# A change to a kernel

A Trainium2 kernel in Tile for eight cores. Each change is traced through the code before it is run; then its result is given, and at the end why.

## The inputs

From the reference program:

~~~python
kernel_name = 'mk_prb_d1_jaxref_r4_b81d77'
~~~

The reference program's inputs, by name, type and shape, before any split over the cores:

~~~text
L0_attn_tokens: bfloat16 [16, 512, 256]
L0_attn_Wqg: bfloat16 [256, 1280]
L0_attn_Wkv: bfloat16 [256, 1280]
L0_attn_Wout: bfloat16 [1024, 256]
L0_ffn_router_weight: bfloat16 [16, 256]
L0_ffn_e_bias: bfloat16 [16]
L0_ffn_gate_w: bfloat16 [16, 128, 256]
L0_ffn_up_w: bfloat16 [16, 128, 256]
L0_ffn_down_w: bfloat16 [16, 256, 128]
L0_ffn_sh_gate_w: bfloat16 [256, 256]
L0_ffn_sh_up_w: bfloat16 [256, 256]
L0_ffn_sh_down_w: bfloat16 [256, 256]
~~~

## The kernel

This version passes the check below.

~~~python
import numpy as np
import concourse.bass as bass
import concourse.tile as tile
from concourse import mybir
from concourse.kernels.custom_comms.mesh import tile_mesh_allgather_device
BF = mybir.dt.bfloat16
F32 = mybir.dt.float32
ALU = mybir.AluOpType
AF = mybir.ActivationFunctionType
AX = mybir.AxisListType
def input_shard_spec():
    return {"L0_attn_tokens": (("core_a", "core_b", "hbm"), None, None)}
def _consts():
    c = np.zeros((128, 128 + 32 + 2 + 2 + 16 + 128), np.float32)
    c[:, :128] = np.eye(128)
    for p in range(128):
        hh = p // 16
        par, s = hh % 2, hh // 2
        for m in range(2):
            c[p, 128 + 16 * m + 8 * par + 4 * m + s] = 1.0
        c[p, 160 + p // 64] = 1.0
        c[p, 162 + par] = 1.0
    for g in range(4):
        for h in range(4):
            c[:, 164 + 4 * g + h] = 1.0 if h < g else 0.0
    c[:, 180:308] = 1.0
    c[:, 180:308:16] = 0.0
    return c
def kernel(tc, ins, outs):
    nc = tc.nc
    x = ins["L0_attn_tokens"]
    Wqg = ins["L0_attn_Wqg"]
    Wkv = ins["L0_attn_Wkv"]
    Wout = ins["L0_attn_Wout"]
    out = outs[0]
    V, S, P, T = nc.vector, nc.scalar, nc.gpsimd, nc.tensor
    NB, TB, NT = 2, 4, 8
    NE = 18
    ctab = nc.inline_tensor(_consts())
    fT_dram = nc.dram_tensor("fT_dram", [NB, 2, 8, 512], BF)
    cT_dram = nc.dram_tensor("cT_dram", [16, 1024], BF)
    import contextlib
    with contextlib.ExitStack() as ctx:
        def pool(name, bufs, **k):
            return ctx.enter_context(tc.tile_pool(name=name, bufs=bufs, **k))
        cp = pool("const", 1)
        wp = pool("w", 1)
        pp = pool("work", 2)
        ps_sim = pool("pssim", 2, space=bass.MemoryType.PSUM)
        ps_gu = pool("psgu", 2, space=bass.MemoryType.PSUM)
        ps_ag = pool("psag", 1, space=bass.MemoryType.PSUM)
        ps_ac = pool("psac", 1, space=bass.MemoryType.PSUM)
        x_sb = cp.tile([128, NT, 256], BF, name="x_sb")
        xv = x.rearrange("b (t p) c -> p (b t) c", p=128)
        cst = cp.tile([128, 308], F32, name="cst")
        wqg = pp.tile([128, 2, 16, 80], BF, name="wqg", tag="vs")
        wkv = wp.tile([128, 2, 16, 80], BF, name="wkv")
        bias_bc = cp.tile([128, 16], BF, name="bias_bc")
        nc.sync.dma_start(out=x_sb[:, 0:2, :], in_=xv[:, 0:2, :])
        nc.scalar.dma_start(out=x_sb[:, 2:4, :], in_=xv[:, 2:4, :])
        nc.sync.dma_start(out=cst[:], in_=ctab[:, :])
        nc.gpsimd.dma_start(out=wkv[:], in_=Wkv.rearrange("(k p) (h d) -> p k h d", p=128, d=80))
        nc.gpsimd.dma_start(out=wqg[:], in_=Wqg.rearrange("(k p) (h d) -> p k h d", p=128, d=80))
        nc.sync.dma_start(out=x_sb[:, 4:8, :], in_=xv[:, 4:8, :])
        nc.sync.dma_start(out=bias_bc[:], in_=ins["L0_ffn_e_bias"][:].partition_broadcast(128))
        rwT = cp.tile([128, 2, 16], BF, name="rwT")
        nc.sync.dma_start_transpose(rwT[:], ins["L0_ffn_router_weight"][:, :])
        xraw = pp.tile([128, 2, 1024], BF, name="xraw", tag="fbc")
        nc.sync.dma_start_transpose(xraw[:], x.rearrange("b n c -> (b n) c"))
        gT = wp.tile([128, 2, NE * 128], BF, name="gT")
        uT = wp.tile([128, 2, NE * 128], BF, name="uT")
        dT = wp.tile([128, NE, 256], BF, name="dT")
        gw = ins["L0_ffn_gate_w"].rearrange("e i h -> (e i) h")
        uw = ins["L0_ffn_up_w"].rearrange("e i h -> (e i) h")
        dw = ins["L0_ffn_down_w"].rearrange("e h i -> (e h) i")
        nc.sync.dma_start_transpose(gT[:, :, 2048:2304], ins["L0_ffn_sh_gate_w"][:, :])
        nc.sync.dma_start_transpose(uT[:, :, 2048:2304], ins["L0_ffn_sh_up_w"][:, :])
        nc.sync.dma_start_transpose(gT[:, :, 0:2048], gw)
        nc.sync.dma_start_transpose(uT[:, :, 0:2048], uw)
        nc.sync.dma_start_transpose(dT[:, 0:16, :].rearrange("p e h -> p (e h)"), dw)
        nc.sync.dma_start_transpose(dT[:, 16:18, :], ins["L0_ffn_sh_down_w"][:, :])
        wo = wp.tile([128, 8, 256], BF, name="wo")
        wov = Wout.rearrange("(i c par d) n -> c par d i n", c=2, par=2, d=64)
        for c in range(2):
            for par in range(2):
                nc.sync.dma_start(out=wo[64 * c:64 * c + 64, 4 * par:4 * par + 4, :], in_=wov[c, par])
        warm = cp.tile([128, 1], F32, name="warm")
        V.memset(warm[:], 0.0)
        S.activation(warm[:], warm[:], AF.Silu)
        ident = cp.tile([128, 128], BF, name="ident")
        V.tensor_copy(ident[:], cst[:, 0:128])
        sel = cp.tile([128, 34], BF, name="sel")
        V.tensor_copy(sel[:], cst[:, 128:162])
        ones = cp.tile([128, 128], BF, name="ones")
        V.memset(ones[:], 1.0)
        mask = [cst[:, 162:163], cst[:, 163:164]]
        tri = cst[:, 164:180]
        scan0 = cst[:, 180:308]
        wq = cp.tile([128, 2, 256], BF, name="wq")
        wk = cp.tile([128, 2, 256], BF, name="wk")
        wg = wp.tile([128, 2, 2, 512], BF, name="wg")
        for k in range(2):
            P.tensor_copy(wq[:, k, :].rearrange("p (h d) -> p h d", d=16), wqg[:, k, :, 0:16])
            P.tensor_copy(wk[:, k, :].rearrange("p (h d) -> p h d", d=16), wkv[:, k, :, 0:16])
            for par in range(2):
                P.tensor_copy(wg[:, k, par, :].rearrange("p (h d) -> p h d", d=64), wqg[:, k, par::2, 16:80])
        I32 = mybir.dt.int32
        def rsqrt(y, xin, n):
            t = pp.tile([128, n], F32, name="nt%d" % n)
            V.tensor_scalar(t[:].bitcast(I32), xin.bitcast(I32), 1, None, ALU.arith_shift_right)
            V.tensor_scalar(y.bitcast(I32), t[:].bitcast(I32), -1.0, 1597463007.0, ALU.mult, ALU.add)
            for _ in range(2):
                V.tensor_tensor(t[:], y, y, ALU.mult)
                V.scalar_tensor_tensor(t[:], t[:], -0.5, xin, ALU.mult, ALU.mult)
                V.scalar_tensor_tensor(y, t[:], 1.5, y, ALU.add, ALU.mult)
        mv = cp.tile([128, NT, 2], F32, name="mv")
        rstd = cp.tile([128, NT], F32, name="rstd")
        vare = cp.tile([128, NT], F32, name="vare")
        xnT = cp.tile([128, 2, 1024], BF, name="xnT")
        for b in range(NB):
            ts4 = slice(4 * b, 4 * b + 4)
            for t in range(4 * b, 4 * b + 4):
                st = pp.tile([128, 6], F32, name="st")
                V.bn_stats(st[:], x_sb[:, t, :])
                V.bn_aggr(mv[:, t, :], st[:])
            V.tensor_scalar(vare[:, ts4], mv[:, ts4, 1], 1e-5, None, ALU.add)
            rsqrt(rstd[:, ts4], vare[:, ts4], 4)
            for t in range(4 * b, 4 * b + 4):
                xn = pp.tile([128, 256], BF, name="xn")
                V.tensor_scalar(xn[:], x_sb[:, t, :], mv[:, t, 0:1], rstd[:, t:t + 1], ALU.subtract, ALU.mult)
                pt = ps_gu.tile([128, 2, 128], BF, name="pt", tag="gu")
                for k in range(2):
                    T.transpose(pt[:, k, :], xn[:, k * 128:(k + 1) * 128], ident[:])
                S.copy(xnT[:, :, t * 128:(t + 1) * 128], pt[:])
        def router():
            lg = ps_gu.tile([128, NT + 1, 16], F32, name="lg", tag="gu")
            for t in range(NT):
                for k in range(2):
                    T.matmul(lg[:, t, :], xraw[:, k, t * 128:(t + 1) * 128], rwT[:, k, :], start=(k == 0), stop=(k == 1))
            for k in range(2):
                T.matmul(lg[:, NT, :], ones[:], rwT[:, k, :], start=(k == 0), stop=(k == 1))
            n = [0]
            def r3(a, b_=16):
                n[0] += 1
                return cp.tile([128, NT, a, b_] if b_ != 16 else [128, NT, a], F32, name="rt%d" % n[0])
            lgs = cp.tile([128, NT + 1, 16], F32, name="lgs")
            V.tensor_copy(lgs[:], lg[:])
            a0 = r3(16)
            V.tensor_tensor(a0[:], mv[:, :, 0:1].broadcast_to([128, NT, 16]), lgs[:, NT:NT + 1, :].broadcast_to([128, NT, 16]), ALU.mult)
            V.tensor_tensor(a0[:], lgs[:, 0:NT, :], a0[:], ALU.subtract)
            V.tensor_tensor(a0[:], a0[:], rstd[:].unsqueeze(2).broadcast_to([128, NT, 16]), ALU.mult)
            th = r3(16)
            S.activation(th[:], a0[:], AF.Tanh, scale=0.5)
            sc = r3(16)
            V.tensor_scalar(sc[:], th[:], 0.5, 0.5, ALU.mult, ALU.add)
            sb_ = r3(16)
            V.tensor_tensor(sb_[:], sc[:], bias_bc[:].unsqueeze(1).broadcast_to([128, NT, 16]), ALU.add)
            s4 = sb_[:].rearrange("p t (g e) -> p t g e", e=4)
            mx, mn = r3(4, 2), r3(4, 2)
            V.tensor_tensor(mx[:], s4[:, :, :, 0:2], s4[:, :, :, 2:4], ALU.max)
            V.tensor_tensor(mn[:], s4[:, :, :, 0:2], s4[:, :, :, 2:4], ALU.min)
            t1, t2, t3 = r3(4, 1), r3(4, 1), r3(4, 1)
            V.tensor_tensor(t1[:], mx[:, :, :, 0:1], mx[:, :, :, 1:2], ALU.max)
            V.tensor_tensor(t2[:], mx[:, :, :, 0:1], mx[:, :, :, 1:2], ALU.min)
            V.tensor_tensor(t3[:], mn[:, :, :, 0:1], mn[:, :, :, 1:2], ALU.max)
            V.tensor_tensor(t2[:], t2[:], t3[:], ALU.max)
            V.tensor_tensor(t1[:], t1[:], t2[:], ALU.add)
            gs = t1[:].rearrange("p t g o -> p t (g o)")
            ga = gs.unsqueeze(2).broadcast_to([128, NT, 4, 4])
            gb = gs.unsqueeze(3).broadcast_to([128, NT, 4, 4])
            gt, ge = r3(4, 4), r3(4, 4)
            V.tensor_tensor(gt[:], ga, gb, ALU.is_gt)
            V.tensor_tensor(ge[:], ga, gb, ALU.is_equal)
            V.tensor_tensor(ge[:].rearrange("p t g h -> p t (g h)"), ge[:].rearrange("p t g h -> p t (g h)"), tri.unsqueeze(1).broadcast_to([128, NT, 16]), ALU.mult)
            V.tensor_tensor(gt[:], gt[:], ge[:], ALU.add)
            rk = r3(4, 1)
            V.tensor_reduce(rk[:].rearrange("p t g o -> p (t g o)"), gt[:].rearrange("p t g h -> p (t g) h"), AX.X, ALU.add)
            V.tensor_scalar(rk[:], rk[:], 1.5, None, ALU.is_lt)
            ms = r3(16)
            V.tensor_tensor(ms[:].rearrange("p t (g e) -> p t g e", e=4), s4, rk[:].broadcast_to([128, NT, 4, 4]), ALU.mult)
            m8 = r3(8)
            for t in range(NT):
                V.max(m8[:, t, :], ms[:, t, :])
            thr = m8[:, :, 3:4].broadcast_to([128, NT, 16])
            sg, se = r3(16), r3(16)
            V.tensor_tensor(sg[:], ms[:], thr, ALU.is_gt)
            V.tensor_tensor(se[:], ms[:], thr, ALU.is_equal)
            need = cp.tile([128, NT], F32, name="need")
            V.tensor_reduce(need[:], sg[:], AX.X, ALU.add)
            V.tensor_scalar(need[:], need[:], -1.0, 4.5, ALU.mult, ALU.add)
            pe = r3(16)
            V.tensor_tensor_scan(pe[:].rearrange("p t e -> p (t e)"), scan0, se[:].rearrange("p t e -> p (t e)"), 0.0, ALU.mult, ALU.add)
            V.tensor_tensor(pe[:], pe[:], need[:].unsqueeze(2).broadcast_to([128, NT, 16]), ALU.is_lt)
            V.tensor_tensor(se[:], se[:], pe[:], ALU.mult)
            V.tensor_tensor(sg[:], sg[:], se[:], ALU.add)
            V.tensor_tensor(sc[:], sc[:], sg[:], ALU.mult)
            sm = cp.tile([128, NT], F32, name="sm")
            V.tensor_reduce(sm[:], sc[:], AX.X, ALU.add)
            V.tensor_scalar(sm[:], sm[:], 1e-20, None, ALU.add)
            V.reciprocal(sm[:], sm[:])
            V.tensor_scalar(sm[:], sm[:], 2.5, None, ALU.mult)
            cb = cp.tile([128, NT, 16], BF, name="cb")
            V.tensor_tensor(cb[:], sc[:], sm[:].unsqueeze(2).broadcast_to([128, NT, 16]), ALU.mult)
            cT = ps_gu.tile([16, 1024], BF, name="cT", tag="gu")
            for t in range(NT):
                T.transpose(cT[:, t * 128:(t + 1) * 128], cb[:, t, :], ident[:])
            cTs = cp.tile([16, 1024], BF, name="cTs")
            V.tensor_copy(cTs[:], cT[:])
            nc.sync.dma_start(out=cT_dram[:, :], in_=cTs[:])
        rr = [0]
        def evac(out_, in_):
            rr[0] += 1
            if rr[0] % 2:
                S.copy(out_, in_)
            else:
                V.tensor_copy(out_, in_)
        st_ = {}
        def proj_qk(b):
            cols = slice(512 * b, 512 * b + 512)
            qT = pp.tile([128, 2, 512], BF, name="qT")
            kT = [pp.tile([128, 2, 512], BF, name="kT%d" % i) for i in range(2)]
            qsq = pp.tile([128, 2, 512], BF, name="qsq", bufs=1)
            ksq = pp.tile([128, 2, 512], BF, name="ksq", bufs=1)
            for m in range(2):
                pk = ps_sim.tile([128, 2, 512], F32, name="pk", tag="sim")
                for w, i in ((wq, 0), (wk, 1)):
                    for k in range(2):
                        T.matmul(pk[:, i, :], w[:, k, m * 128:(m + 1) * 128], xnT[:, k, cols], start=(k == 0), stop=(k == 1))
                S.copy(qT[:, m, :], pk[:, 0, :])
                S.activation(ksq[:, m, :], pk[:, 1, :], AF.Square)
                V.tensor_scalar(kT[0][:, m, :], pk[:, 1, :], mask[0], None, ALU.mult)
                V.tensor_scalar(kT[1][:, m, :], pk[:, 1, :], mask[1], None, ALU.mult)
                P.tensor_tensor(qsq[:, m, :], qT[:, m, :], qT[:, m, :], ALU.mult)
            ss = ps_gu.tile([128, 2, TB, 16], F32, name="ss", tag="gu")
            for i, sq in ((0, qsq), (1, ksq)):
                for t in range(TB):
                    for m in range(2):
                        T.matmul(ss[:, i, t, :], sq[:, m, t * 128:(t + 1) * 128], sel[:, 16 * m:16 * m + 16], start=(m == 0), stop=(m == 1))
            nrm = pp.tile([128, 3, TB * 16], F32, name="nrm")
            V.tensor_copy(nrm[:, 0:2, :], ss[:].rearrange("p i t h -> p i (t h)"))
            st_[b] = dict(qT=qT, kT=kT, nrm=nrm)
        def proj_v(b):
            vs = pp.tile([128, TB, 1024], BF, name="vs")
            nrm = st_[b]["nrm"]
            vrs = []
            for t in range(TB):
                toks = slice(512 * b + 128 * t, 512 * b + 128 * t + 128)
                pv = ps_sim.tile([128, 2, 512], F32, name="pv", tag="sim")
                for par in range(2):
                    for k in range(2):
                        T.matmul(pv[:, par, :], xnT[:, k, toks], wkv[:, k, par::2, 16:80], start=(k == 0), stop=(k == 1))
                vr = pp.tile([128, 1024], BF, name="vr", tag="at", bufs=10)
                S.copy(vr[:], pv[:].rearrange("p a d -> p (a d)"))
                vq = pp.tile([128, 16, 64], BF, name="vq", tag="at", bufs=10)
                V.tensor_tensor(vq[:].rearrange("p h d -> p (h d)"), vr[:], vr[:], ALU.mult)
                V.tensor_reduce(nrm[:, 2, 16 * t:16 * t + 16], vq[:], AX.X, ALU.add)
                vrs.append(vr)
            V.tensor_scalar(nrm[:], nrm[:], 1e-24, None, ALU.max)
            ry = pp.tile([128, 3, TB * 16], F32, name="ry")
            rsqrt(ry[:].rearrange("p i n -> p (i n)"), nrm[:].rearrange("p i n -> p (i n)"), 192)
            rr2 = pp.tile([128, 2, TB * 16], F32, name="rr2")
            V.tensor_tensor(rr2[:], ry[:, 0:2, :], ry[:, 0:2, :], ALU.mult)
            V.tensor_tensor(ry[:, 2, :], ry[:, 2, :], rr2[:, 1, :], ALU.mult)
            for t in range(TB):
                V.tensor_tensor(vs[:, t, :].rearrange("p (h d) -> p h d", d=64), vrs[t][:].rearrange("p (h d) -> p h d", d=64),
                                ry[:, 2, 16 * t:16 * t + 16].unsqueeze(2).broadcast_to([128, 16, 64]), ALU.mult)
            st_[b]["vs"] = vs
            st_[b]["sq"] = rr2[:, 0, :].rearrange("p (t h) -> p t h", h=16)
        def proj_g(b, pr):
            cols = slice(512 * b, 512 * b + 512)
            par, i = pr // 4, pr % 4
            pg = ps_gu.tile([128, 512], F32, name="pg", tag="gu")
            for k in range(2):
                T.matmul(pg[:], wg[:, k, par, 128 * i:128 * i + 128], xnT[:, k, cols], start=(k == 0), stop=(k == 1))
            sl = pp.tile([128, 512], BF, name="sl")
            S.activation(sl[:], pg[:], AF.Silu)
            G = pp.tile([128, 512], BF, name="G", bufs=3)
            S.activation(G[:], sl[:], AF.Tanh)
            return G
        hs = {}
        late = []
        cbc = {}
        def moe(b, e):
            cols = slice(512 * b, 512 * b + 512)
            if e < 16 and e % 2 == 0:
                cb4 = pp.tile([128, 2, 512], BF, name="cb4", bufs=3)
                nc.sync.dma_start(out=cb4[:], in_=cT_dram[e:e + 2, cols].partition_broadcast(128))
                cbc[b] = cb4
            pgu = [ps_gu.tile([128, 512], F32, name="pgu", tag="gu") for _ in range(2)]
            for w, p_ in ((gT, pgu[0]), (uT, pgu[1])):
                for k in range(2):
                    T.matmul(p_[:], w[:, k, e * 128:(e + 1) * 128], xnT[:, k, cols], start=(k == 0), stop=(k == 1))
            sg = pp.tile([128, 512], BF, name="sgm")
            S.activation(sg[:], pgu[0][:], AF.Silu)
            h = pp.tile([128, 512], BF, name="h", bufs=20)
            if e < 16:
                tt = pp.tile([128, 512], BF, name="tt")
                V.tensor_tensor(tt[:], pgu[1][:], sg[:], ALU.mult)
                late.append(P.tensor_tensor(h[:], tt[:], cbc[b][:, e % 2, :], ALU.mult))
            else:
                V.tensor_tensor(h[:], pgu[1][:], sg[:], ALU.mult)
            hs[b, e] = h
        kinds = "CBBCBCBBCB"
        kc = [0]
        def attn_par(b, par, fill):
            s = st_[b]
            qT, kT, vs = s["qT"], s["kT"][par], s["vs"]
            if par == 0:
                s["o1"] = pp.tile([128, 8, 512], BF, name="o1", bufs=1)
            o1 = s["o1"]
            rsq = pp.tile([128, 4, 512], BF, name="rsq", bufs=1)
            for m in range(2):
                at = {}
                for j in range(TB):
                    for a in range(2):
                        pst = ps_sim.tile([128, 2, 512], F32, name="pst", tag="sim")
                        for c in range(2):
                            r = slice(32 * (2 * a + c), 32 * (2 * a + c) + 32)
                            T.matmul(pst[:, c, :], kT[r, m, j * 128:(j + 1) * 128], qT[r, m, :], start=True, stop=True)
                        A_ = pp.tile([128, 2, 512], BF, name="at", tag="at", bufs=10)
                        kind = kinds[kc[0] % len(kinds)]
                        kc[0] += 1
                        rl = pp.tile([128, 2, 512], BF, name="rl", bufs=4)
                        if kind in "AD":
                            V.tensor_scalar(rl[:], pst[:], 0.0, None, ALU.max)
                        else:
                            S.activation(rl[:], pst[:], AF.Relu)
                        (V if kind in "AB" else P).tensor_tensor(A_[:], rl[:], rl[:], ALU.mult)
                        at[j, a] = A_
                    fill()
                for a in range(2):
                    pr = 4 * par + 2 * m + a
                    G = proj_g(b, pr)
                    pa = ps_ag.tile([128, 512], F32, name="pa")
                    for j in range(TB):
                        for c in range(2):
                            T.matmul(pa[64 * c:64 * c + 64, :], vs[:, j, (2 * pr + c) * 64:(2 * pr + c) * 64 + 64], at[j, a][:, c, :],
                                     start=(j == 0), stop=(j == TB - 1))
                    S.activation(rsq[:, 2 * m + a, :], pa[:], AF.Square)
                    V.tensor_tensor(o1[:, pr, :], pa[:], G[:], ALU.mult)
            sr = ps_gu.tile([128, TB, 4, 2], F32, name="sr", tag="gu")
            for t in range(TB):
                for i in range(4):
                    T.matmul(sr[:, t, i, :], rsq[:, i, t * 128:(t + 1) * 128], sel[:, 32:34], start=True, stop=True)
            sq = s["sq"][:, :, 8 * par:8 * par + 8]
            n0 = pp.tile([128, TB, 8], F32, name="n0")
            V.tensor_scalar(n0[:], sr[:].rearrange("p t i c -> p t (i c)"), 1e-37, None, ALU.max)
            y_ = pp.tile([128, TB, 8], F32, name="y_")
            rsqrt(y_[:].rearrange("p t i -> p (t i)"), n0[:].rearrange("p t i -> p (t i)"), 32)
            V.tensor_tensor(n0[:], n0[:], y_[:], ALU.mult)
            V.tensor_tensor(n0[:], n0[:], sq, ALU.mult)
            tn = pp.tile([128, TB, 8], F32, name="tn")
            S.activation(tn[:], n0[:], AF.Tanh)
            V.scalar_tensor_tensor(y_[:], sq, 1e12, y_[:], ALU.mult, ALU.min)
            Fb = pp.tile([128, TB, 8], BF, name="Fb")
            V.tensor_tensor(Fb[:], y_[:], tn[:], ALU.mult)
            fT = ps_gu.tile([8, 512], BF, name="fT", tag="gu")
            for t in range(TB):
                T.transpose(fT[:, t * 128:(t + 1) * 128], Fb[:, t, :], ident[:])
            fTs = pp.tile([8, 512], BF, name="fTs")
            V.tensor_copy(fTs[:], fT[:])
            nc.sync.dma_start(out=fT_dram[b, par], in_=fTs[:])
            fbc = pp.tile([128, 4, 512], BF, name="fbc", tag="fbc")
            for c in range(2):
                nc.sync.dma_start(out=fbc[64 * c:64 * c + 64, :, :], in_=fT_dram[b, par, c::2, :].partition_broadcast(64))
            for i in range(4):
                (V if i % 2 else P).tensor_tensor(o1[:, 4 * par + i, :], o1[:, 4 * par + i, :], fbc[:, i, :], ALU.mult)
        fin = {}
        def down(b, t):
            if t == 0:
                fin[b] = cp.tile([128, TB, 256], BF, name="fin%d" % b)
            pc = ps_ac.tile([128, 256], F32, name="pc")
            tk = slice(t * 128, t * 128 + 128)
            for e in range(NE):
                T.matmul(pc[:], hs[b, e][:, tk], dT[:, e, :], start=(e == 0), stop=False)
            for i in range(8):
                T.matmul(pc[:], st_[b]["o1"][:, i, tk], wo[:, i, :], start=False, stop=(i == 7))
            V.tensor_tensor(fin[b][:, t, :], pc[:], x_sb[:, 4 * b + t, :], ALU.add)
        gat = nc.dram_tensor("gat", [8, 128, TB * 256], BF)
        ev = [pp.tile([128, 8, 256], BF, name="ev1", bufs=4) for _ in range(TB)]
        ov = out.rearrange("(r b) (t p) c -> b p r t c", b=NB, p=128)
        def send(cc, sem, dst, src):
            inc = cc.remote_dma_broadcast_einops(dst, src, remote_sem=sem, repeat="R p f -> S p R f")
            cc.wait_inc(sem, inc, acquire=[dst])
        proj_qk(0)
        proj_v(0)
        todo = [(b, e) for b in range(NB) for e in [16, 17] + list(range(16))]
        def fill():
            if todo:
                moe(*todo.pop(0))
        fill()
        fill()
        router()
        attn_par(0, 0, fill)
        proj_qk(1)
        proj_v(1)
        attn_par(0, 1, fill)
        while todo and todo[0][0] == 0:
            fill()
        with tc.collective(replica_groups=[list(range(8))], shared_outs=[gat[:, :, :]] + [e_[:] for e_ in ev], sems=1 + TB) as cc:
            tc.add_manual_dep(cc.barrier_signals[0], late[12].ins.name, mybir.DependencyInfo(mybir.DependencyClass.NoSync, mybir.DependencyReason.DATA), reason="late entry")
            for t in range(TB):
                down(0, t)
            inc = cc.remote_dma_broadcast_einops(gat[:, :, :], fin[0][:].rearrange("p t c -> p (t c)"), remote_sem=cc.sems[0], repeat="R p f -> S R p f")
            cc.wait_inc(cc.sems[0], inc, acquire=[gat[:, :, :]])
            for r in range(8):
                nc.sync.dma_start(out=ov[0, :, r, :, :], in_=gat[r].rearrange("p (t c) -> p t c", c=256))
            attn_par(1, 0, fill)
            attn_par(1, 1, fill)
            while todo:
                fill()
            for t in range(TB):
                down(1, t)
                send(cc, cc.sems[1 + t], ev[t][:], fin[1][:, t, :])
                nc.sync.dma_start(out=ov[1, :, :, t, :], in_=ev[t][:])
~~~

## The check

Each version is built for the chip and then run in the instruction-level simulator with its race detector on. The run must end, and the outputs must be finite and agree with the reference within bounds. A version can fail by a data race, a semaphore race, a deadlock, NaN or inf, wrong values, a read of memory that it has not written, or a refusal by the build. The simulator fills memory that was never written with NaN and refuses most reads of bytes that still belong to an earlier tile. Tile gives a tile its slot at its first write; tiles of one tag take their slots in the order in which the code first writes them, while other ready work may be reordered; a deadlock over slots is found when the kernel is built.

## Change 1, to the kernel above

~~~diff
--- before.py
+++ after.py
@@ -1,3 +1,4 @@
+import ml_dtypes
 import numpy as np
 import concourse.bass as bass
 import concourse.tile as tile
@@ -11,7 +12,8 @@
 def input_shard_spec():
     return {"L0_attn_tokens": (("core_a", "core_b", "hbm"), None, None)}
 def _consts():
-    c = np.zeros((128, 128 + 32 + 2 + 2 + 16 + 128), np.float32)
+    c = np.zeros((128, 674), np.float32)
+    f = np.zeros((128, 146), np.float32)
     c[:, :128] = np.eye(128)
     for p in range(128):
         hh = p // 16
@@ -19,13 +21,16 @@
         for m in range(2):
             c[p, 128 + 16 * m + 8 * par + 4 * m + s] = 1.0
         c[p, 160 + p // 64] = 1.0
-        c[p, 162 + par] = 1.0
+        f[p, par] = 1.0
     for g in range(4):
         for h in range(4):
-            c[:, 164 + 4 * g + h] = 1.0 if h < g else 0.0
-    c[:, 180:308] = 1.0
-    c[:, 180:308:16] = 0.0
-    return c
+            f[:, 2 + 4 * g + h] = 1.0 if h < g else 0.0
+    f[:, 18:146] = 1.0
+    f[:, 18:146:16] = 0.0
+    for i in range(4):
+        for p in range(128):
+            c[2 * i + p // 64, 162 + 128 * i + p] = 1.0
+    return c.astype(ml_dtypes.bfloat16), f
 def kernel(tc, ins, outs):
     nc = tc.nc
     x = ins["L0_attn_tokens"]
@@ -36,7 +41,9 @@
     V, S, P, T = nc.vector, nc.scalar, nc.gpsimd, nc.tensor
     NB, TB, NT = 2, 4, 8
     NE = 18
-    ctab = nc.inline_tensor(_consts())
+    cc_, ff_ = _consts()
+    ctab = nc.inline_tensor(cc_, name="ctab")
+    ftab = nc.inline_tensor(ff_, name="ftab")
     fT_dram = nc.dram_tensor("fT_dram", [NB, 2, 8, 512], BF)
     cT_dram = nc.dram_tensor("cT_dram", [16, 1024], BF)
     import contextlib
@@ -50,22 +57,35 @@
         ps_gu = pool("psgu", 2, space=bass.MemoryType.PSUM)
         ps_ag = pool("psag", 1, space=bass.MemoryType.PSUM)
         ps_ac = pool("psac", 1, space=bass.MemoryType.PSUM)
+        bank = ps_ac.tile([128, 512], F32, name="bank")
+        def small(shape, dtype):
+            ap = bank[0:shape[0], 256:512]
+            if dtype == BF:
+                ap = ap.bitcast(BF)
+            ap = ap[:, 0:int(np.prod(shape[1:]))]
+            if len(shape) == 3:
+                ap = ap.rearrange("p (a b) -> p a b", b=shape[2])
+            elif len(shape) == 4:
+                ap = ap.rearrange("p (a b c) -> p a b c", b=shape[2], c=shape[3])
+            return ap
         x_sb = cp.tile([128, NT, 256], BF, name="x_sb")
         xv = x.rearrange("b (t p) c -> p (b t) c", p=128)
-        cst = cp.tile([128, 308], F32, name="cst")
+        cst = cp.tile([128, 674], BF, name="cst")
+        fst = cp.tile([128, 146], F32, name="fst")
         wqg = pp.tile([128, 2, 16, 80], BF, name="wqg", tag="vs")
-        wkv = wp.tile([128, 2, 16, 80], BF, name="wkv")
+        wkv = pp.tile([128, 2, 16, 80], BF, name="wkv", tag="evk", bufs=1)
         bias_bc = cp.tile([128, 16], BF, name="bias_bc")
         nc.sync.dma_start(out=x_sb[:, 0:2, :], in_=xv[:, 0:2, :])
         nc.scalar.dma_start(out=x_sb[:, 2:4, :], in_=xv[:, 2:4, :])
         nc.sync.dma_start(out=cst[:], in_=ctab[:, :])
+        nc.sync.dma_start(out=fst[:], in_=ftab[:, :])
         nc.gpsimd.dma_start(out=wkv[:], in_=Wkv.rearrange("(k p) (h d) -> p k h d", p=128, d=80))
         nc.gpsimd.dma_start(out=wqg[:], in_=Wqg.rearrange("(k p) (h d) -> p k h d", p=128, d=80))
         nc.sync.dma_start(out=x_sb[:, 4:8, :], in_=xv[:, 4:8, :])
         nc.sync.dma_start(out=bias_bc[:], in_=ins["L0_ffn_e_bias"][:].partition_broadcast(128))
         rwT = cp.tile([128, 2, 16], BF, name="rwT")
         nc.sync.dma_start_transpose(rwT[:], ins["L0_ffn_router_weight"][:, :])
-        xraw = pp.tile([128, 2, 1024], BF, name="xraw", tag="fbc")
+        xraw = pp.tile([128, 2, 1024], BF, name="xraw", tag="fbc", bufs=1)
         nc.sync.dma_start_transpose(xraw[:], x.rearrange("b n c -> (b n) c"))
         gT = wp.tile([128, 2, NE * 128], BF, name="gT")
         uT = wp.tile([128, 2, NE * 128], BF, name="uT")
@@ -87,15 +107,14 @@
         warm = cp.tile([128, 1], F32, name="warm")
         V.memset(warm[:], 0.0)
         S.activation(warm[:], warm[:], AF.Silu)
-        ident = cp.tile([128, 128], BF, name="ident")
-        V.tensor_copy(ident[:], cst[:, 0:128])
-        sel = cp.tile([128, 34], BF, name="sel")
-        V.tensor_copy(sel[:], cst[:, 128:162])
+        ident = cst[:, 0:128]
+        sel = cst[:, 128:162]
         ones = cp.tile([128, 128], BF, name="ones")
         V.memset(ones[:], 1.0)
-        mask = [cst[:, 162:163], cst[:, 163:164]]
-        tri = cst[:, 164:180]
-        scan0 = cst[:, 180:308]
+        e8 = cst[0:8, 162:674].rearrange("p (i c) -> p i c", c=128)
+        mask = [fst[:, 0:1], fst[:, 1:2]]
+        tri = fst[:, 2:18]
+        scan0 = fst[:, 18:146]
         wq = cp.tile([128, 2, 256], BF, name="wq")
         wk = cp.tile([128, 2, 256], BF, name="wk")
         wg = wp.tile([128, 2, 2, 512], BF, name="wg")
@@ -117,7 +136,7 @@
         rstd = cp.tile([128, NT], F32, name="rstd")
         vare = cp.tile([128, NT], F32, name="vare")
         xnT = cp.tile([128, 2, 1024], BF, name="xnT")
-        for b in range(NB):
+        def ln(b):
             ts4 = slice(4 * b, 4 * b + 4)
             for t in range(4 * b, 4 * b + 4):
                 st = pp.tile([128, 6], F32, name="st")
@@ -130,10 +149,10 @@
                 V.tensor_scalar(xn[:], x_sb[:, t, :], mv[:, t, 0:1], rstd[:, t:t + 1], ALU.subtract, ALU.mult)
                 pt = ps_gu.tile([128, 2, 128], BF, name="pt", tag="gu")
                 for k in range(2):
-                    T.transpose(pt[:, k, :], xn[:, k * 128:(k + 1) * 128], ident[:])
+                    T.transpose(pt[:, k, :], xn[:, k * 128:(k + 1) * 128], ident)
                 S.copy(xnT[:, :, t * 128:(t + 1) * 128], pt[:])
         def router():
-            lg = ps_gu.tile([128, NT + 1, 16], F32, name="lg", tag="gu")
+            lg = small([128, NT + 1, 16], F32)
             for t in range(NT):
                 for k in range(2):
                     T.matmul(lg[:, t, :], xraw[:, k, t * 128:(t + 1) * 128], rwT[:, k, :], start=(k == 0), stop=(k == 1))
@@ -201,12 +220,15 @@
             V.tensor_scalar(sm[:], sm[:], 2.5, None, ALU.mult)
             cb = cp.tile([128, NT, 16], BF, name="cb")
             V.tensor_tensor(cb[:], sc[:], sm[:].unsqueeze(2).broadcast_to([128, NT, 16]), ALU.mult)
-            cT = ps_gu.tile([16, 1024], BF, name="cT", tag="gu")
-            for t in range(NT):
-                T.transpose(cT[:, t * 128:(t + 1) * 128], cb[:, t, :], ident[:])
-            cTs = cp.tile([16, 1024], BF, name="cTs")
-            V.tensor_copy(cTs[:], cT[:])
-            nc.sync.dma_start(out=cT_dram[:, :], in_=cTs[:])
+            cbt.append(cb)
+        cbt = []
+        def router2(b):
+            cT = small([16, 512], BF)
+            for t in range(TB):
+                T.transpose(cT[:, t * 128:(t + 1) * 128], cbt[0][:, 4 * b + t, :], ident)
+            cTs = pp.tile([16, 512], BF, name="cTs")
+            S.copy(cTs[:], cT[:])
+            nc.sync.dma_start(out=cT_dram[:, 512 * b:512 * b + 512], in_=cTs[:])
         rr = [0]
         def evac(out_, in_):
             rr[0] += 1
@@ -219,8 +241,8 @@
             cols = slice(512 * b, 512 * b + 512)
             qT = pp.tile([128, 2, 512], BF, name="qT")
             kT = [pp.tile([128, 2, 512], BF, name="kT%d" % i) for i in range(2)]
-            qsq = pp.tile([128, 2, 512], BF, name="qsq", bufs=1)
-            ksq = pp.tile([128, 2, 512], BF, name="ksq", bufs=1)
+            qk2 = pp.tile([128, 2, 2, 512], BF, name="qk2", tag="ev2", bufs=1)
+            qsq, ksq = qk2[:, 0], qk2[:, 1]
             for m in range(2):
                 pk = ps_sim.tile([128, 2, 512], F32, name="pk", tag="sim")
                 for w, i in ((wq, 0), (wk, 1)):
@@ -231,7 +253,7 @@
                 V.tensor_scalar(kT[0][:, m, :], pk[:, 1, :], mask[0], None, ALU.mult)
                 V.tensor_scalar(kT[1][:, m, :], pk[:, 1, :], mask[1], None, ALU.mult)
                 P.tensor_tensor(qsq[:, m, :], qT[:, m, :], qT[:, m, :], ALU.mult)
-            ss = ps_gu.tile([128, 2, TB, 16], F32, name="ss", tag="gu")
+            ss = small([128, 2, TB, 16], F32)
             for i, sq in ((0, qsq), (1, ksq)):
                 for t in range(TB):
                     for m in range(2):
@@ -239,22 +261,23 @@
             nrm = pp.tile([128, 3, TB * 16], F32, name="nrm")
             V.tensor_copy(nrm[:, 0:2, :], ss[:].rearrange("p i t h -> p i (t h)"))
             st_[b] = dict(qT=qT, kT=kT, nrm=nrm)
-        def proj_v(b):
-            vs = pp.tile([128, TB, 1024], BF, name="vs")
+        def proj_v(b, t):
+            if t == 0:
+                st_[b]["vs"] = pp.tile([128, TB, 1024], BF, name="vs")
+            vs = st_[b]["vs"]
             nrm = st_[b]["nrm"]
-            vrs = []
-            for t in range(TB):
-                toks = slice(512 * b + 128 * t, 512 * b + 128 * t + 128)
-                pv = ps_sim.tile([128, 2, 512], F32, name="pv", tag="sim")
-                for par in range(2):
-                    for k in range(2):
-                        T.matmul(pv[:, par, :], xnT[:, k, toks], wkv[:, k, par::2, 16:80], start=(k == 0), stop=(k == 1))
-                vr = pp.tile([128, 1024], BF, name="vr", tag="at", bufs=10)
-                S.copy(vr[:], pv[:].rearrange("p a d -> p (a d)"))
-                vq = pp.tile([128, 16, 64], BF, name="vq", tag="at", bufs=10)
-                V.tensor_tensor(vq[:].rearrange("p h d -> p (h d)"), vr[:], vr[:], ALU.mult)
-                V.tensor_reduce(nrm[:, 2, 16 * t:16 * t + 16], vq[:], AX.X, ALU.add)
-                vrs.append(vr)
+            toks = slice(512 * b + 128 * t, 512 * b + 128 * t + 128)
+            pv = ps_sim.tile([128, 2, 512], F32, name="pv", tag="sim")
+            for par in range(2):
+                for k in range(2):
+                    T.matmul(pv[:, par, :], xnT[:, k, toks], wkv[:, k, par::2, 16:80], start=(k == 0), stop=(k == 1))
+            S.copy(vs[:, t, :], pv[:].rearrange("p a d -> p (a d)"))
+            vq = pp.tile([128, 16, 64], BF, name="vq", bufs=1)
+            (V if t % 2 else P).tensor_tensor(vq[:].rearrange("p h d -> p (h d)"), vs[:, t, :], vs[:, t, :], ALU.mult)
+            V.tensor_reduce(nrm[:, 2, 16 * t:16 * t + 16], vq[:], AX.X, ALU.add)
+        def norm_v(b):
+            vs = st_[b]["vs"]
+            nrm = st_[b]["nrm"]
             V.tensor_scalar(nrm[:], nrm[:], 1e-24, None, ALU.max)
             ry = pp.tile([128, 3, TB * 16], F32, name="ry")
             rsqrt(ry[:].rearrange("p i n -> p (i n)"), nrm[:].rearrange("p i n -> p (i n)"), 192)
@@ -262,9 +285,8 @@
             V.tensor_tensor(rr2[:], ry[:, 0:2, :], ry[:, 0:2, :], ALU.mult)
             V.tensor_tensor(ry[:, 2, :], ry[:, 2, :], rr2[:, 1, :], ALU.mult)
             for t in range(TB):
-                V.tensor_tensor(vs[:, t, :].rearrange("p (h d) -> p h d", d=64), vrs[t][:].rearrange("p (h d) -> p h d", d=64),
-                                ry[:, 2, 16 * t:16 * t + 16].unsqueeze(2).broadcast_to([128, 16, 64]), ALU.mult)
-            st_[b]["vs"] = vs
+                v3 = vs[:, t, :].rearrange("p (h d) -> p h d", d=64)
+                (V if t % 2 == 0 else P).tensor_tensor(v3, v3, ry[:, 2, 16 * t:16 * t + 16].unsqueeze(2).broadcast_to([128, 16, 64]), ALU.mult)
             st_[b]["sq"] = rr2[:, 0, :].rearrange("p (t h) -> p t h", h=16)
         def proj_g(b, pr):
             cols = slice(512 * b, 512 * b + 512)
@@ -292,7 +314,7 @@
                     T.matmul(p_[:], w[:, k, e * 128:(e + 1) * 128], xnT[:, k, cols], start=(k == 0), stop=(k == 1))
             sg = pp.tile([128, 512], BF, name="sgm")
             S.activation(sg[:], pgu[0][:], AF.Silu)
-            h = pp.tile([128, 512], BF, name="h", bufs=20)
+            h = pp.tile([128, 512], BF, name="h", bufs=24)
             if e < 16:
                 tt = pp.tile([128, 512], BF, name="tt")
                 V.tensor_tensor(tt[:], pgu[1][:], sg[:], ALU.mult)
@@ -302,43 +324,43 @@
             hs[b, e] = h
         kinds = "CBBCBCBBCB"
         kc = [0]
-        def attn_par(b, par, fill):
+        def sim(b, par, m, a, j):
             s = st_[b]
-            qT, kT, vs = s["qT"], s["kT"][par], s["vs"]
-            if par == 0:
-                s["o1"] = pp.tile([128, 8, 512], BF, name="o1", bufs=1)
-            o1 = s["o1"]
-            rsq = pp.tile([128, 4, 512], BF, name="rsq", bufs=1)
-            for m in range(2):
-                at = {}
-                for j in range(TB):
-                    for a in range(2):
-                        pst = ps_sim.tile([128, 2, 512], F32, name="pst", tag="sim")
-                        for c in range(2):
-                            r = slice(32 * (2 * a + c), 32 * (2 * a + c) + 32)
-                            T.matmul(pst[:, c, :], kT[r, m, j * 128:(j + 1) * 128], qT[r, m, :], start=True, stop=True)
-                        A_ = pp.tile([128, 2, 512], BF, name="at", tag="at", bufs=10)
-                        kind = kinds[kc[0] % len(kinds)]
-                        kc[0] += 1
-                        rl = pp.tile([128, 2, 512], BF, name="rl", bufs=4)
-                        if kind in "AD":
-                            V.tensor_scalar(rl[:], pst[:], 0.0, None, ALU.max)
-                        else:
-                            S.activation(rl[:], pst[:], AF.Relu)
-                        (V if kind in "AB" else P).tensor_tensor(A_[:], rl[:], rl[:], ALU.mult)
-                        at[j, a] = A_
-                    fill()
-                for a in range(2):
-                    pr = 4 * par + 2 * m + a
-                    G = proj_g(b, pr)
-                    pa = ps_ag.tile([128, 512], F32, name="pa")
-                    for j in range(TB):
-                        for c in range(2):
-                            T.matmul(pa[64 * c:64 * c + 64, :], vs[:, j, (2 * pr + c) * 64:(2 * pr + c) * 64 + 64], at[j, a][:, c, :],
-                                     start=(j == 0), stop=(j == TB - 1))
-                    S.activation(rsq[:, 2 * m + a, :], pa[:], AF.Square)
-                    V.tensor_tensor(o1[:, pr, :], pa[:], G[:], ALU.mult)
-            sr = ps_gu.tile([128, TB, 4, 2], F32, name="sr", tag="gu")
+            qT, kT = s["qT"], s["kT"][par]
+            pst = ps_sim.tile([128, 2, 512], F32, name="pst", tag="sim")
+            for c in range(2):
+                r = slice(32 * (2 * a + c), 32 * (2 * a + c) + 32)
+                T.matmul(pst[:, c, :], kT[r, m, j * 128:(j + 1) * 128], qT[r, m, :], start=True, stop=True)
+            A_ = pp.tile([128, 2, 512], BF, name="at", bufs=10)
+            kind = kinds[kc[0] % len(kinds)]
+            kc[0] += 1
+            rl = pp.tile([128, 2, 512], BF, name="rl", bufs=3)
+            if kind in "AD":
+                V.tensor_scalar(rl[:], pst[:], 0.0, None, ALU.max)
+            else:
+                S.activation(rl[:], pst[:], AF.Relu)
+            (V if kind in "AB" else P).tensor_tensor(A_[:], rl[:], rl[:], ALU.mult)
+            return A_
+        def aggr(b, par, m, a, at):
+            s = st_[b]
+            if par == 0 and m == 0 and a == 0:
+                s["o1"] = pp.tile([128, 8, 512], BF, name="o1")
+            if m == 0 and a == 0:
+                s["rsq", par] = pp.tile([128, 4, 512], BF, name="rsq", bufs=1)
+            o1, rsq, vs = s["o1"], s["rsq", par], s["vs"]
+            pr = 4 * par + 2 * m + a
+            G = proj_g(b, pr)
+            pa = ps_ag.tile([128, 512], F32, name="pa")
+            for j in range(TB):
+                for c in range(2):
+                    T.matmul(pa[64 * c:64 * c + 64, :], vs[:, j, (2 * pr + c) * 64:(2 * pr + c) * 64 + 64], at[j][:, c, :],
+                             start=(j == 0), stop=(j == TB - 1))
+            S.activation(rsq[:, 2 * m + a, :], pa[:], AF.Square)
+            V.tensor_tensor(o1[:, pr, :], pa[:], G[:], ALU.mult)
+        def fac(b, par):
+            s = st_[b]
+            rsq = s["rsq", par]
+            sr = small([128, TB, 4, 2], F32)
             for t in range(TB):
                 for i in range(4):
                     T.matmul(sr[:, t, i, :], rsq[:, i, t * 128:(t + 1) * 128], sel[:, 32:34], start=True, stop=True)
@@ -354,62 +376,120 @@
             V.scalar_tensor_tensor(y_[:], sq, 1e12, y_[:], ALU.mult, ALU.min)
             Fb = pp.tile([128, TB, 8], BF, name="Fb")
             V.tensor_tensor(Fb[:], y_[:], tn[:], ALU.mult)
-            fT = ps_gu.tile([8, 512], BF, name="fT", tag="gu")
-            for t in range(TB):
-                T.transpose(fT[:, t * 128:(t + 1) * 128], Fb[:, t, :], ident[:])
+            s["Fb", par] = Fb
+        def fac2(b, par, last):
+            s = st_[b]
+            Fb, o1 = s["Fb", par], s["o1"]
+            fT = small([8, 512], BF)
+            for t in range(TB):
+                T.transpose(fT[:, t * 128:(t + 1) * 128], Fb[:, t, :], ident)
             fTs = pp.tile([8, 512], BF, name="fTs")
             V.tensor_copy(fTs[:], fT[:])
+            if last:
+                for i in range(4):
+                    fp = ps_gu.tile([128, 512], F32, name="fp", tag="gu")
+                    T.matmul(fp[:], e8[:, i, :], fTs[:], start=True, stop=True)
+                    V.tensor_tensor(o1[:, 4 * par + i, :], o1[:, 4 * par + i, :], fp[:], ALU.mult)
+                return
             nc.sync.dma_start(out=fT_dram[b, par], in_=fTs[:])
-            fbc = pp.tile([128, 4, 512], BF, name="fbc", tag="fbc")
+            fbc = pp.tile([128, 4, 512], BF, name="fbc", tag="fbc", bufs=1)
             for c in range(2):
                 nc.sync.dma_start(out=fbc[64 * c:64 * c + 64, :, :], in_=fT_dram[b, par, c::2, :].partition_broadcast(64))
             for i in range(4):
-                (V if i % 2 else P).tensor_tensor(o1[:, 4 * par + i, :], o1[:, 4 * par + i, :], fbc[:, i, :], ALU.mult)
+                P.tensor_tensor(o1[:, 4 * par + i, :], o1[:, 4 * par + i, :], fbc[:, i, :], ALU.mult)
         fin = {}
-        def down(b, t):
+        def down_e(b, t, pc):
+            tk = slice(t * 128, t * 128 + 128)
+            for e in range(NE):
+                T.matmul(pc, hs[b, e][:, tk], dT[:, e, :], start=(e == 0), stop=False)
+        def down_o(b, t, pc, i0, i1):
+            tk = slice(t * 128, t * 128 + 128)
+            for i in range(i0, i1):
+                T.matmul(pc, st_[b]["o1"][:, i, tk], wo[:, i, :], start=False, stop=(i == 7))
+        def down_f(b, t, pc):
             if t == 0:
                 fin[b] = cp.tile([128, TB, 256], BF, name="fin%d" % b)
-            pc = ps_ac.tile([128, 256], F32, name="pc")
-            tk = slice(t * 128, t * 128 + 128)
-            for e in range(NE):
-                T.matmul(pc[:], hs[b, e][:, tk], dT[:, e, :], start=(e == 0), stop=False)
-            for i in range(8):
-                T.matmul(pc[:], st_[b]["o1"][:, i, tk], wo[:, i, :], start=False, stop=(i == 7))
-            V.tensor_tensor(fin[b][:, t, :], pc[:], x_sb[:, 4 * b + t, :], ALU.add)
+            V.tensor_tensor(fin[b][:, t, :], pc, x_sb[:, 4 * b + t, :], ALU.add)
+        pcs = {}
+        def d0a(t):
+            pcs[t] = bank[:, 0:256]
+            down_e(0, t, pcs[t])
+        def d0b(t):
+            down_o(0, t, pcs[t], 0, 8)
+            down_f(0, t, pcs[t])
         gat = nc.dram_tensor("gat", [8, 128, TB * 256], BF)
-        ev = [pp.tile([128, 8, 256], BF, name="ev1", bufs=4) for _ in range(TB)]
         ov = out.rearrange("(r b) (t p) c -> b p r t c", b=NB, p=128)
         def send(cc, sem, dst, src):
             inc = cc.remote_dma_broadcast_einops(dst, src, remote_sem=sem, repeat="R p f -> S p R f")
             cc.wait_inc(sem, inc, acquire=[dst])
+        def attention(b, fillers):
+            order = [(par, m, a) for par in range(2) for m in range(2) for a in range(2)]
+            total = sum(c for c, _ in fillers) or 1.0
+            done = 0.0
+            later = []
+            n = 0
+            for par, m, a in order:
+                at = {}
+                for j in range(TB):
+                    at[j] = sim(b, par, m, a, j)
+                    n += 1
+                    while fillers and done < total * n / 32:
+                        c, f = fillers.pop(0)
+                        f()
+                        done += c
+                    for item in [l for l in later if l[0] <= n]:
+                        later.remove(item)
+                        item[1]()
+                later.append((n + 2, lambda par=par, m=m, a=a, at=at: aggr(b, par, m, a, at)))
+                if (m, a) == (1, 1):
+                    later.append((n + 3, lambda par=par: fac(b, par)))
+                    later.append((n + 6, lambda par=par: fac2(b, par, b == 1 and par == 1)))
+            while fillers:
+                fillers.pop(0)[1]()
+            return [l[1] for l in later]
+        ln(0)
         proj_qk(0)
-        proj_v(0)
-        todo = [(b, e) for b in range(NB) for e in [16, 17] + list(range(16))]
-        def fill():
-            if todo:
-                moe(*todo.pop(0))
-        fill()
-        fill()
-        router()
-        attn_par(0, 0, fill)
-        proj_qk(1)
-        proj_v(1)
-        attn_par(0, 1, fill)
-        while todo and todo[0][0] == 0:
-            fill()
+        moe(0, 16)
+        for t in range(TB):
+            proj_v(0, t)
+        norm_v(0)
+        moe(0, 17)
+        f0 = [(0.5, router), (1.5, lambda: ln(1)), (2.0, lambda: proj_qk(1)), (0.4, lambda: router2(0)), (0.4, lambda: router2(1))]
+        f0 += [(1.05, lambda e=e: moe(0, e)) for e in range(8)]
+        for t in range(TB):
+            f0.append((1.05, lambda t=t: proj_v(1, t)))
+            f0.append((1.05, lambda t=t: moe(0, 8 + t)))
+        f0.append((0.3, lambda: norm_v(1)))
+        f0 += [(1.05, lambda e=e: moe(0, e)) for e in range(12, 16)]
+        rest = attention(0, f0)
+        ev = [pp.tile([128, 8, 256], BF, name="ev%d" % t, tag=tg, bufs=1) for t, tg in enumerate(["ev0", "ev1", "ev2", "evk"])]
         with tc.collective(replica_groups=[list(range(8))], shared_outs=[gat[:, :, :]] + [e_[:] for e_ in ev], sems=1 + TB) as cc:
             tc.add_manual_dep(cc.barrier_signals[0], late[12].ins.name, mybir.DependencyInfo(mybir.DependencyClass.NoSync, mybir.DependencyReason.DATA), reason="late entry")
-            for t in range(TB):
-                down(0, t)
-            inc = cc.remote_dma_broadcast_einops(gat[:, :, :], fin[0][:].rearrange("p t c -> p (t c)"), remote_sem=cc.sems[0], repeat="R p f -> S R p f")
-            cc.wait_inc(cc.sems[0], inc, acquire=[gat[:, :, :]])
-            for r in range(8):
-                nc.sync.dma_start(out=ov[0, :, r, :, :], in_=gat[r].rearrange("p (t c) -> p t c", c=256))
-            attn_par(1, 0, fill)
-            attn_par(1, 1, fill)
-            while todo:
-                fill()
-            for t in range(TB):
-                down(1, t)
+            def gather0():
+                inc = cc.remote_dma_broadcast_einops(gat[:, :, :], fin[0][:].rearrange("p t c -> p (t c)"), remote_sem=cc.sems[0], repeat="R p f -> S R p f")
+                cc.wait_inc(cc.sems[0], inc, acquire=[gat[:, :, :]])
+            def store0():
+                for r in range(8):
+                    nc.sync.dma_start(out=ov[0, :, r, :, :], in_=gat[r].rearrange("p (t c) -> p t c", c=256))
+            m1 = [(1.05, lambda e=e: moe(1, e)) for e in [16, 17] + list(range(16))]
+            f1 = [(0.1, r) for r in rest] + m1[:4]
+            for t in range(TB):
+                f1 += [(2.5, lambda t=t: d0a(t)), m1[4 + 2 * t], (1.1, lambda t=t: d0b(t)), m1[5 + 2 * t]]
+            f1 += [(0.0, gather0)] + m1[12:16] + [(0.0, store0)] + m1[16:]
+            rest = attention(1, f1)
+            ptile = [ps_sim.tile([128, 2, 512], F32, name="pcl", tag="sim") for _ in range(2)]
+            pcl = [ptile[t // 2][:, t % 2, 0:256] for t in range(TB)]
+            rest[0]()
+            for t in range(2):
+                down_e(1, t, pcl[t])
+            rest[1]()
+            for t in range(2, 4):
+                down_e(1, t, pcl[t])
+            for t in range(TB):
+                down_o(1, t, pcl[t], 0, 4)
+            rest[2]()
+            for t in range(TB):
+                down_o(1, t, pcl[t], 4, 8)
+                down_f(1, t, pcl[t])
                 send(cc, cc.sems[1 + t], ev[t][:], fin[1][:, t, :])
                 nc.sync.dma_start(out=ov[1, :, :, t, :], in_=ev[t][:])
~~~

### Trace

1. The diff, hunk by hunk.
 - `_consts` now returns a bf16 table [128, 674] and an fp32 table [128, 146]. Tiles `cst` and `fst` hold them; `ident`, `sel` and `e8` become views.
 - `bank` is one [128, 512] F32 PSUM tile. `small()` carves columns 256:512; `d0a` uses 0:256.
 - `wkv` moves to tag "evk", `qk2` to "ev2"; `xraw`/`fbc` get bufs=1, `rl` 3, `h` 24, `o1` 2, and `vq` its own slot.
 - The loop `for b in range(NB)` becomes `def ln(b)`.
 - `router` uses `small` and hands `cb` to `router2(b)`, which writes half of `cT_dram`.
 - `proj_v` is split by t; `norm_v` scales `vs` in place.
 - `attn_par` becomes `sim`, `aggr`, `fac`, `fac2`; `down` becomes `down_e`, `down_o`, `down_f`.
 - `attention(b, fillers)` interleaves. The main sequence, `ev` tiles and tail are rewritten.

2. Constants. Columns 0:128, 128:162 and 162:674 are identity, selectors and `e8`: 674 in all. In `fst`, 2 + 16 + 128 = 146. All values are 0 or 1, exact in bf16. `e8` row 2i + p//64 matches fT row 2i + c, which the DRAM path reads through `fT_dram[b, par, c::2, :]`. The operands [8,128] and [8,512] both start at partition 0. Closed.

3. PSUM space: sim 2 × 2 banks, gu 2, ag 1, ac 1 make 8. `small` has 256 fp32 columns: lg 144, ss 128, sr 32, and fT and cT 512 bf16. All fit.

4. SBUF, bytes per partition.
 - cp: x_sb 4096, cst 1348, fst 584, wq and wk 2048, xnT 4096, fins 4096, router tiles 7296, the rest about 484; about 24048.
 - wp: 27648 + 4096 + 4096 = 35840.
 - pp: vs 16384, evk 5120, fbc 4096, nt 1824, st and xn 1072, cTs 2048, qT/kT 12288, ev2 4096, nrm/ry/rr2 4096, vq 2048, sl 2048, G 3072, cb4 6144, sgm/tt 4096, h 24576, at 20480, rl 6144, o1 16384, rsq 4096, n0/y_/tn/Fb 896, fTs 2048, ev0/ev1 8192; 151248.
 - The total is 211136 against about 208 KiB = 212992. It fits, narrowly; 32-byte padding of the few odd tiles adds far less than 1856.

5. Does each value moved into a function get written before its first read? The main sequence runs `ln(0)`, which writes `mv[:, t, :]` for t = 0..3 and `rstd[:, 0:4]`. Then come `proj_qk(0)` (xnT columns 0:512 only, written), `moe(0, 16)`, `proj_v(0, t)`, `norm_v(0)`, `moe(0, 17)`. Experts 16 and 17 do not read `cbc`. All of these find their inputs.

6. Next is `f0 = [(0.5, router), (1.5, lambda: ln(1)), ...]`. In `attention(0, f0)`, after the first `sim`, n = 1 and the loop `while fillers and done < total * n / 32` starts from done = 0, so `router` is popped first. Its 0.5 is below total/32 (total = 4.8 + 24 × 1.05 + 0.3 = 30.3, a share of 0.947), so `ln(1)` is popped second, still at n = 1. The order is router, then ln(1).

7. What does `router` read? `V.tensor_tensor(a0[:], mv[:, :, 0:1].broadcast_to([128, NT, 16]), ...)` spans t = 0..7, and `rstd[:].unsqueeze(2).broadcast_to([128, NT, 16])` spans all 8 columns. Columns 4..7 of both are written only in `ln(1)`, by `V.bn_aggr(mv[:, t, :], st[:])` and `rsqrt(rstd[:, ts4], ...)`.
 Could reordering save it? Dependencies follow the traced order, so the later writes are write-after-read against the router's reads and must follow them. Does anything else fill these bytes? No memset of `mv` or `rstd` is present, and pool "const" has one slot per name, so no tile owned them before. The reads hit never-written bytes on every schedule. In the version before, both batches' loops ran before `router()`, so this is new.

8. What follows: `a0[:, 4:8, :]` is NaN, then `th`, `sc`, `cb`, then batch 1's gates. The first event is the read itself, in the router's first multiply.

9. Remaining places. The `h` tag: 18 tiles of batch 0 leave 6 of 24 free, and m1[0..9] precede `d0a(3)`. The write of m1[6]'s h waits for a release by `d0a(3)`. `tt` then holds m1[6] and m1[7], while m1[8] and m1[9] each keep one gu slot. `d0a(3)` needs `bank` and the n0 read in `fac(1,0)`, which needs `aggr(1,0,1,1)` and its `pg`. That `pg` is written after m1[8] and before m1[9] (n = 18 against n = 20), and one gu slot is free once m1[8]'s Silu has read. So `d0a(3)` can run and the chain opens.

10. `bank` with an open group. f1 totals 0.3 + 18.9 + 10 + 4.4 = 33.6, or 1.05 per step. `d0a(3)` is popped with done = 21.6, at n = 21 (22.05). `d0b(3)` is popped with done = 25.15, at n = 24 (25.2). `fac2(1, 0)` was queued at n = 16 + 6 = 22, so its four transposes into `small([8, 512], BF)` fall between. The Trainium skill's PSUM page states that a 2-byte PE transpose clears the bank's bits as `first_mm` does, over the quadrants written, here partitions 0–31.
 On the chip `down_o`'s first matmul, with start=False, then overwrites the expert sum there, so 32 tokens of `fin[0][:, 3]` lose it. `d0b(3)` cannot slip ahead: `V.tensor_copy(fTs[:], fT[:])` reads the same bank of the same tile and is traced before it. This is a second fault. `fac(1, 0)` at n = 19 comes after `d0b(2)` (popped at n = 19 with done = 19.45) and harms nothing.

11. The tail: `pcl` puts four groups in four banks of two sim tiles, and `rest` has three entries (`aggr`, `fac`, `fac2`, due at 34, 35, 38). `ev2` and `evk` are first written as `ev` after the last reads of `qk2` and `wkv`. These close.

12. Ranking: the read of `mv[:, 4:8]` and `rstd[:, 4:8]` is certain on every schedule and comes early, in the router. The cleared written-bits come much later. The build has no visible reason to refuse. The forecast is a read of memory that was never written, which would show as NaN in the router's arithmetic.

Verdict before the run: it reads memory that it has not written, or goes out of bounds (chance of passing: 3 in 100).

### Result

The version read memory that it had not written, or went out of bounds.

~~~text
concourse.bass_interp.WorkerFailure: Worker process crashed during simulation: 1 (exit code 1), 2 (exit code 1), 3 (exit code 1), 4 (exit code 1), 5 (exit code 1), 6 (exit code 1), 7 (exit code 1), 8 (exit code 1)
Worker 1 raised RuntimeError: Attempt to read data for sbuf tensor mv_164 (id: 23) accessed memory that's partially uninitialized
(The other workers' errors are in this exception's `raised`, and on stderr.)
~~~

## Trying a fix

Step 7 found it: `mv_164` in worker 1's message is `mv`, half written when `router` precedes `ln(1)`. A repair must write `mv[:, 4:8]` and `rstd[:, 4:8]` first. Step 10's second fault goes too: `fac2(1, 0)` must trace between `d0b(2)` and `d0a(3)`.

~~~diff
--- before.py
+++ after.py
@@ -444,5 +444,5 @@
                 if (m, a) == (1, 1):
                     later.append((n + 3, lambda par=par: fac(b, par)))
-                    later.append((n + 6, lambda par=par: fac2(b, par, b == 1 and par == 1)))
+                    later.append((n + 4, lambda par=par: fac2(b, par, b == 1 and par == 1)))
             while fillers:
                 fillers.pop(0)[1]()
@@ -455,5 +455,5 @@
         norm_v(0)
         moe(0, 17)
-        f0 = [(0.5, router), (1.5, lambda: ln(1)), (2.0, lambda: proj_qk(1)), (0.4, lambda: router2(0)), (0.4, lambda: router2(1))]
+        f0 = [(1.5, lambda: ln(1)), (0.5, router), (2.0, lambda: proj_qk(1)), (0.4, lambda: router2(0)), (0.4, lambda: router2(1))]
         f0 += [(1.05, lambda e=e: moe(0, e)) for e in range(8)]
         for t in range(TB):
~~~

`ln(1)` now pops at n = 1, `router` at n = 2. `fac2(1, 0)` comes at n = 20, after `d0b(2)` at 19 and before `d0a(3)` at 21; its copy out of `bank` holds `d0a(3)` back. The new risk is the `h` chain: `d0a(3)` now also waits for `fac2(1, 0)`, but `fT` needs no gu slot, so it should open. Hidden faults in slots or the collective remain possible. Chance of passing: 77 in 100.

The patched version passed the check.

The pass confirms that tracing `ln(1)` before `router` cures the read of unwritten statistics; the patched version was not run on a chip. The second edit was not tested alone, so its need is unproven. "`fac2(1, 0)` must trace between `d0b(2)` and `d0a(3)`" is too strong: after `d0b(3)`, or with `fT` in another bank, would do. It gives up freedom, as `d0a(3)` now waits for that call, and its place rests on the filler costs.

## Why change 1 failed

The deciding rule is the code's order of writer and reader: a write traced after a read must follow it on every schedule, and the checker refuses the read. Before the change, the loop `for b in range(NB)` normalised both batches before `router()` was called.

The second fault, which no run reached, has its own rule. The Trainium skill's PSUM page says that a transpose of 2-byte elements clears the written-bits of its bank over the quadrants it writes. An open sum there is then overwritten by the next matmul without `first_mm`. Before the change `pc` and `fT` were tiles of different PSUM pools.

A chip would be harmed by the first fault as well: the code never gives the router batch 1's statistics, so its gates come from whatever the bytes held (not run).

The trace in hindsight. Steps 6 and 7 decided it. Step 6 is false in "total = 4.8 + 24 × 1.05 + 0.3 = 30.3, a share of 0.947": the 1.05 entries number 8 + 8 + 4 = 20, so the total is 26.1 and the share 0.816. The order stands, since `router` is popped first whatever the share. Step 12 is false in "which would show as NaN in the router's arithmetic": the simulator stopped with an error at the read of `mv` itself, the place that step 8 names as the first event. Step 8's list of NaN values, from `a0[:, 4:8, :]` on, is false for the same reason: the run never got that far.

Step 10's second fault was not reached in the first run, and the patched version moves `fac2(1, 0)` out of the open group, so neither run shows it. It rests on the count of the pops and the PSUM rule.

To carry over. When a loop over batches becomes a function queued among other fillers, check for each queued consumer which index range it reads, and that every call writing that range is queued before it. When queued calls write the same PSUM bank in the same 32-partition quadrant, check also that none starts a group or transposes there while another's sum is open.
